# A change to a kernel

A Trainium2 kernel in raw Bass for eight cores. Each change is traced through the code before it is run; then its result is given, and at the end why.

## The inputs

From the reference program:

~~~python
kernel_name = 'mk_prb_d1_jaxref_2048_a9c745'
~~~

The reference program's inputs, by name, type and shape, before any split over the cores:

~~~text
L0_attn_x: float32 [2, 8192, 2048]
L0_attn_Wq: float32 [2048, 2048]
L0_attn_bq: float32 [2048]
L0_attn_Wk: float32 [2048, 512]
L0_attn_bk: float32 [512]
L0_attn_Wv: float32 [2048, 512]
L0_attn_bv: float32 [512]
L0_attn_Wo: float32 [2048, 2048]
L0_attn_bo: float32 [2048]
L0_ffn_wq_gate: int32 [5632, 2048]
L0_ffn_s_gate: float32 [5632]
L0_ffn_wq_up: int32 [5632, 2048]
L0_ffn_s_up: float32 [5632]
L0_ffn_wq_down: int32 [2048, 5632]
L0_ffn_s_down: float32 [2048]
~~~

## The kernel

This version passes the check below. Parts that the changes do not touch are left out, as marked.

~~~python
import collections
import contextlib
import math
import numpy as np
import concourse.bass as bass
import concourse.mybir as mybir
from concourse.bass_utils import run_bass_kernel_spmd
F32 = mybir.dt.float32
BF16 = mybir.dt.bfloat16
U8 = mybir.dt.uint8
AF = mybir.ActivationFunctionType
ALU = mybir.AluOpType
AX = mybir.AxisListType
T = 8192
D = 2048
OWN = 2048
NCH = 16
NHT = 44
NSLOT = 5
EXPS = 1.0 / math.sqrt(128.0)
LN_EPS = 1e-5
UNITS = [(s, h) for s in range(4) for h in range(16)]
PAIRS = [(u, p) for u, (s, _) in enumerate(UNITS) for p in range(8 * (s + 1))]
PAIR_NO = {up: i for i, up in enumerate(PAIRS)}
RING = [(s, g, j) for s in range(4) for g in range(4) for j in range(s + 1)]
RING_NO = {c: n for n, c in enumerate(RING)}
JOB_MM = {"T": 8, "K": 16, "V": 16, "KN": 4, "CK": 1, "Q": 16, "QN": 4, "CQ": 1, "AT": 4, "WO": 16}
JOB_COST = {"T": 2.5, "K": 16, "V": 16, "KN": 4, "CK": 1, "Q": 16, "QN": 4, "CQ": 1, "AT": 1.2, "WO": 16}
def job_order():
    jobs = []
    for r in range(NCH):
        big = [("V", r, t4) for t4 in range(4)] + [("K", r, g) for g in range(4)]
        nxt = [("T", 4 * (r + 1) + i // 2, i % 2) for i in range(8)] if r + 1 < NCH else []
        inside = [[] for _ in range(8)]
        if r == 0:
            for i in range(3):
                inside[i] = [(3, ("T", i + 1, 0)), (9, ("T", i + 1, 1))]
            for i in range(4):
                inside[4 + i] = [(4, nxt[2 * i]), (10, nxt[2 * i + 1])]
        else:
            for i, t in enumerate(nxt):
                inside[i].append((7, t))
        if r and r % 4 == 0:
            inside[0].append((13, ("QN", r // 4 - 1, 3)))
            inside[1].append((13, ("CQ", r // 4 - 1, 3)))
        elif r:
            inside[0].append((13, ("KN", r - 1, 0)))
        jobs += list(zip(big, inside))
        if r % 4 == 3:
            s = r // 4
            inside = [[] for _ in range(16)]
            inside[0].append((12, ("KN", r, 0)))
            inside[1].append((8, ("CK", s, 0)))
            for g in range(3):
                inside[4 * g + 4].append((12, ("QN", s, g)))
                inside[4 * g + 5].append((8, ("CQ", s, g)))
            jobs += [(("Q", s, h), inside[h]) for h in range(16)]
    for o in range(16):
        for s in range(3):
            inside = []
            if (o, s) == (0, 0):
                inside = [(12, ("QN", 3, 3))]
            elif (o, s) == (0, 1):
                inside = [(8, ("CQ", 3, 3))]
            jobs.append((("WO", o, s), inside))
    return jobs
# ... lines 67 to 70 left out
    at = [0]
    pending = collections.deque()
    done = set()
    def small(job):
        seq.append(("J", job, 0, JOB_MM[job[0]]))
        done.add(job)
        return JOB_COST[job[0]]
    def step_job(n, i):
        job, inside = bg[0]
# ... lines 80 to 87 left out
        at[0] = m1
# ... lines 89 to 93 left out
    def flush(job, i):
        while job not in done:
            step_job(16, i)
    def left_to(mark):
        total = 0.0
        for n, (job, inside) in enumerate(bg):
            total += (16 - (at[0] if n == 0 else 0)) * cost[job]
            total += sum(JOB_COST[j[0]] for _, j in inside)
            if job == mark:
                return total
        return 0.0
    def blocked(units_done):
        if not bg:
            return True
        job = bg[0][0]
        return job[0] == "Q" and job[1] > 0 and (job[1] - 1) * 16 + job[2] >= units_done
# ... lines 110 to 148 left out
SEQ = schedule()
JOB_NO = {}
JOB_BANK = {}
BANK_JOBS = ([], [])
# ... lines 153 to 171 left out
SEQ_END = {it[1]: x for x, it in enumerate(SEQ) if it[0] == "J" and it[3] == JOB_MM[it[1][0]]}
SEQ_AV = {it[1]: x for x, it in enumerate(SEQ) if it[0] == "AV"}
WO_LIST = [j for j in JOB_NO if j[0] == "WO"]
WO_NO = {j: n for n, j in enumerate(WO_LIST)}
ROPE_LIST = [j for j in sorted(SEQ_END, key=SEQ_END.get) if j[0] in ("K", "Q")]
ROPE_NO = {j: n for n, j in enumerate(ROPE_LIST)}
WOW_NO = {(o, 0): o for o in range(16)}
WOW_NO.update({(o, 1): 16 + o for o in range(16)})
def ring_last_pair(n):
    s, g, j = RING[n]
    return PAIR_NO[(16 * s + 4 * g + 3, 8 * j + 7)]
def ring_trigger():
    at = {}
    for n, (s, g, j) in enumerate(RING):
        x = SEQ_END[("K", 4 * j + 3, 3)]
        if n >= NSLOT:
            x = max(x, SEQ_AV[ring_last_pair(n - NSLOT)])
        at.setdefault(x, []).append(n)
    return at
RING_AT = ring_trigger()
def build_program():
    nc = bass.Bass("TRN2", target_bir_lowering=False)
    x_in = nc.dram_tensor("x_perm", [T, D], F32, kind="ExternalInput").ap()
    x_own = nc.dram_tensor("x_ownT", [16, 128, OWN], F32, kind="ExternalInput").ap()
    wq = nc.dram_tensor("wq_t", [128, 16, 2048], F32, kind="ExternalInput").ap()
    wk = nc.dram_tensor("wk_t", [128, 8192], F32, kind="ExternalInput").ap()
    wv = nc.dram_tensor("wv_t", [128, 8192], F32, kind="ExternalInput").ap()
    wo = nc.dram_tensor("wo_t", [128, 16, 2048], F32, kind="ExternalInput").ap()
    bq_t = nc.dram_tensor("bq_t", [128, 16], F32, kind="ExternalInput").ap()
    bk_t = nc.dram_tensor("bk_t", [128, 4], F32, kind="ExternalInput").ap()
    bv_t = nc.dram_tensor("bv_t", [128, 4], F32, kind="ExternalInput").ap()
    bo_t = nc.dram_tensor("bo_t", [128, 16], F32, kind="ExternalInput").ap()
    wg_d = nc.dram_tensor("wg8", [128, 44, 2048], U8, kind="ExternalInput").ap()
    wu_d = nc.dram_tensor("wu8", [128, 44, 2048], U8, kind="ExternalInput").ap()
    wd_d = nc.dram_tensor("wd8", [128, 16, 44 * 128], U8, kind="ExternalInput").ap()
    sg_t = nc.dram_tensor("sg_t", [128, 44], F32, kind="ExternalInput").ap()
    su_t = nc.dram_tensor("su_t", [128, 44], F32, kind="ExternalInput").ap()
    sd_t = nc.dram_tensor("sd_t", [128, 16], F32, kind="ExternalInput").ap()
    ktab_in = nc.dram_tensor("ktab", [16, 128, 1024], F32, kind="ExternalInput").ap()
    qtab_in = nc.dram_tensor("qtab", [4, 128, 1024], F32, kind="ExternalInput").ap()
    mask_in = nc.dram_tensor("mask", [128, 128], F32, kind="ExternalInput").ap()
    ident_in = nc.dram_tensor("ident", [128, 128], F32, kind="ExternalInput").ap()
    out = nc.dram_tensor("out", [16, 128, OWN], F32, kind="ExternalOutput").ap()
    kt_scr = nc.dram_tensor("kt_scr", [4, 128, T], BF16, kind="Internal").ap()
    v_scr = nc.dram_tensor("v_scr", [128, 64, 4, 129], BF16, kind="Internal").ap()
    xo_scr = nc.dram_tensor("xo_scr", [16, 128, OWN], BF16, kind="Internal").ap()
    ft_scr = nc.dram_tensor("ft_scr", [16, 128, OWN], BF16, kind="Internal").ap()
    acc_scr = nc.dram_tensor("acc_scr", [16, 128, OWN], F32, kind="Internal").ap()
    xo_pv = xo_scr.rearrange("a p c -> p a c")
    ft_pv = ft_scr.rearrange("a p c -> p a c")
    def at(name, off, shape, dt):
        return nc.alloc_sbuf_tensor_at(name, shape, dt, offset=off).ap()
    top = [16896]
    def take(name, shape, dt):
        size = int(np.prod(shape[1:])) * {F32: 4, BF16: 2, U8: 1}[dt]
        ap = at(name, top[0], shape, dt)
        top[0] += (size + 31) & ~31
        return ap
    R1 = top[0]
    wkb = take("wkb", [128, 8192], BF16)
    wvb = take("wvb", [128, 8192], BF16)
    xnT = [take(f"xnT{i}", [128, 16, 512], BF16) for i in range(2)]
    xb = [take(f"xb{i}", [128, D], F32) for i in range(2)]
    ktab = take("ktab_s", [128, 1024], F32)
    kb = [take(f"kb{i}", [128, 512], F32) for i in range(2)]
    R2 = top[0]
# ... lines 238 to 240 left out
    R3 = top[0]
# ... lines 242 to 248 left out
    vst = [take(f"vst{i}", [128, 4, 129], BF16) for i in range(2)]
# ... lines 250 to 252 left out
    qtab = take("qtab_s", [128, 1024], F32)
    R3_END = top[0]
    assert R2 - R1 == 90112 and R3 - R2 == 32768
    QT = R3 + NSLOT * (4096 + 4128)
    bvs = take("bvs", [128, 4], F32)
    bqs = take("bqs", [128, 16], F32)
    bks = take("bks", [128, 4], F32)
    sgs = take("sgs", [128, 44], F32)
    sus = take("sus", [128, 44], F32)
    sds = take("sds", [128, 16], F32)
    bos = take("bos", [128, 16], F32)
    ident_bf = take("ident_bf", [128, 128], BF16)
    id4 = take("id4", [4, 4], F32)
    maskb = take("maskb", [128, 2, 64], BF16)
# ... lines 267 to 273 left out
    mkrun = take("mkrun", [4, 1], F32)
    mq4 = take("mq4", [4, 1], F32)
    dgk = take("dgk", [4, 4], BF16)
    dgq = take("dgq", [4, 4], BF16)
# ... lines 278 to 285 left out
    assert top[0] <= 229376, top[0]
    xe = [at(f"xe{i}", R3 + 8192 * i, [128, D], F32) for i in range(4)]
    ident_f = at("ident_f", R3 + 32768, [128, 128], F32)
    mask_f = at("mask_f", R3 + 33280, [128, 128], F32)
    xbuf = [xb[0], xb[1]] + xe + [xb[j % 2] for j in range(6, 64)]
    feat = [at(f"feat{i}", R1 + 16384 * i, [128, 16, 512], BF16) for i in range(4)]
    ost = [at(f"ost{i}", R1 + 65536 + 2048 * i, [128, 512], F32) for i in range(3)]
# ... lines 293 to 296 left out
    FW = [QT, R3]
    wg8 = [at(f"wg8_{i}", FW[i], [128, 2048], U8) for i in range(2)]
    wu8 = [at(f"wu8_{i}", FW[i] + 2048, [128, 2048], U8) for i in range(2)]
# ... lines 300 to 302 left out
    wd8 = [at(f"wd8_{i}", R3 + 20480 + 5632 * i, [128, 44 * 128], U8) for i in range(2)]
# ... lines 304 to 307 left out
    P = nc.alloc_psum_tensor("P", [128, 4096], F32).ap()
    BK = [P[:, 512 * i: 512 * (i + 1)] for i in range(8)]
    BKH = [b.bitcast(BF16) for b in BK]
    SB = [P[:, 1024 * i: 1024 * (i + 1)].rearrange("p (t c) -> p t c", t=2) for i in range(2)]
    AVQ = P[:, 2048:2048 + 684].rearrange("p (a c) -> p a c", a=4)
    with contextlib.ExitStack() as stack:
        def sem(name):
            return stack.enter_context(nc.semaphore(name))
        s_id = sem("ident_ld")
        s_const = sem("const_ld")
        s_prep = sem("const_ready")
        s_vones = sem("v_ones")
        s_wk_ld = [sem(f"wk_ld{i}") for i in range(4)]
        s_wv_ld = [sem(f"wv_ld{i}") for i in range(4)]
        s_x_ld = [sem(f"x_ld{i}") for i in range(2)]
        s_xe_ld = [sem(f"xe_ld{i}") for i in range(4)]
# ... lines 324 to 372 left out
        def bank_of(job):
            return 6 + JOB_BANK[job][0]
        def job_done(e, job):
            b, k = JOB_BANK[job]
            e.wait_ge(s_bgmm[b], k + 1)
        def roped(e, *job):
            e.wait_ge(s_rope, ROPE_NO[job] + 1)
        def job_evicted(e, *jobs):
            for b in range(2):
                n = max([JOB_BANK[j][1] + 1 for j in jobs if JOB_BANK[j][0] == b], default=0)
                if n:
                    e.wait_ge(s_bgev[b], n)
        def x_loaded(e, j):
            if 2 <= j < 6:
                e.wait_ge(s_xe_ld[j - 2], 16)
            else:
                e.wait_ge(s_x_ld[j % 2], 16 if j < 2 else 16 * ((j - 6) // 2 + 2))
        def kv_stored(e, g, r):
            e.wait_ge(s_kst[g % 2], 16 * (2 * r + g // 2 + 1))
            e.wait_ge(s_vst[0], 32 * (r + 1))
            e.wait_ge(s_vst[1], 32 * (r + 1))
        def on_scalar(job):
            return (job[0] == "V" and job[1] < 4) or (job[0] == "T" and job[1] < 16 and job[2] == 1)
        LAST_JOBS = sorted(JOB_NO, key=JOB_NO.get)[-2:]
        NPAIR = len(PAIRS)
        EARLY = PAIR_NO[(59, 31)]
        def sync_program(e):
            e.dma_start(out=xb[0][:], in_=x_in[0:128, :]).then_inc(s_x_ld[0], 16)
            e.dma_start(out=ident_f[:], in_=ident_in[:, :]).then_inc(s_id, 16)
            for j in range(1, 6):
                e.dma_start(out=xbuf[j][:], in_=x_in[128 * j:128 * (j + 1), :]).then_inc(
                    s_x_ld[1] if j == 1 else s_xe_ld[j - 2], 16)
            e.dma_start(out=mask_f[:], in_=mask_in[:, :]).then_inc(s_const, 16)
            e.dma_start(out=bqs[:], in_=bq_t[:, :]).then_inc(s_const, 16)
            e.dma_start(out=bks[:], in_=bk_t[:, :]).then_inc(s_const, 16)
            e.dma_start(out=id4[:], in_=ident_in[0:4, 0:4]).then_inc(s_const, 16)
            e.dma_start(out=ktab[:], in_=ktab_in[0]).then_inc(s_ktab, 16)
            for j in range(6, 8):
                e.wait_ge(s_xn, j - 5)
                e.dma_start(out=xb[j % 2][:], in_=x_in[128 * j:128 * (j + 1), :]
                            ).then_inc(s_x_ld[j % 2], 16)
            e.dma_start(out=bvs[:], in_=bv_t[:, :]).then_inc(s_const, 16)
            e.dma_start(out=sgs[:], in_=sg_t[:, :]).then_inc(s_const, 16)
            e.dma_start(out=sus[:], in_=su_t[:, :]).then_inc(s_const, 16)
            e.dma_start(out=sds[:], in_=sd_t[:, :]).then_inc(s_const, 16)
            e.dma_start(out=bos[:], in_=bo_t[:, :]).then_inc(s_const, 16)
            e.dma_start(out=qtab[:], in_=qtab_in[0]).then_inc(s_qtab, 16)
            for x, it in enumerate(SEQ):
                if it[0] == "J":
                    job, m0, m1 = it[1:]
                    kind, a, b = job
                    if m1 == JOB_MM["T"] and kind == "T" and b == 0 and 8 <= a + 3 < 64:
                        e.wait_ge(s_xn, a + 2)
                        e.dma_start(out=xb[(a + 1) % 2][:],
                                    in_=x_in[(a + 3) * 128:(a + 4) * 128, :]
                                    ).then_inc(s_x_ld[(a + 1) % 2], 16)
                    if m0 == 0 and kind == "WO":
                        w = WO_NO[job]
# ... lines 431 to 438 left out
                    if m1 == JOB_MM[kind]:
                        if kind == "K":
# ... lines 441 to 444 left out
                            if b == 3 and a + 1 < NCH:
                                e.dma_start(out=ktab[:], in_=ktab_in[a + 1]).then_inc(s_ktab, 16)
                        elif kind == "V":
                            job_evicted(e, job)
# ... lines 449 to 463 left out
                        elif kind == "Q" and b == 15:
                            if a < 3:
                                roped(e, "Q", a, 15)
                                e.dma_start(out=qtab[:], in_=qtab_in[a + 1]).then_inc(s_qtab, 16)
                            else:
                                job_done(e, job)
# ... lines 470 to 488 left out
                if it == ("AV", EARLY):
                    e.wait_ge(s_s, EARLY + 1)
                    e.dma_start(out=wg8[0][:], in_=wg_d[:, 0]).then_inc(s_g_ld[0], 16)
                    e.dma_start(out=wu8[0][:], in_=wu_d[:, 0]).then_inc(s_u_ld[0], 16)
                elif it[0] == "F":
                    e.wait_ge(s_av, NPAIR)
                    e.dma_start(out=wg8[1][:], in_=wg_d[:, 1]).then_inc(s_g_ld[1], 16)
                    e.dma_start(out=wu8[1][:], in_=wu_d[:, 1]).then_inc(s_u_ld[1], 16)
                for n in RING_AT.get(x, ()):
                    s, g, j = RING[n]
                    if n >= NSLOT:
                        e.wait_ge(s_av, ring_last_pair(n - NSLOT) + 1)
                    else:
                        e.wait_ge(s_prep, 2)
                    kv_stored(e, g, 4 * j + 3)
                    e.dma_start(out=kring[n % NSLOT][:],
# ... lines 505 to 509 left out
            for F in range(2):
# ... lines 511 to 514 left out
                for ht in range(NHT):
# ... lines 516 to 518 left out
                    e.wait_ge(s_gc, n - 1)
                    e.dma_start(out=wg8[pp][:], in_=wg_d[:, ht]).then_inc(s_g_ld[pp], 16)
                    e.wait_ge(s_uc, n - 1)
                    e.dma_start(out=wu8[pp][:], in_=wu_d[:, ht]).then_inc(s_u_ld[pp], 16)
                for m in range(16 * F, 16 * F + 16):
                    o = m % 16
                    if m >= 2:
                        e.wait_ge(s_dc, m - 1)
                    e.dma_start(out=wd8[m % 2][:], in_=wd_d[:, o]).then_inc(s_d_ld[m % 2], 16)
                    if m == 6:
                        e.dma_start(out=wg8[0][:], in_=wg_d[:, 0]).then_inc(s_g_ld[0], 16)
                        e.dma_start(out=wu8[0][:], in_=wu_d[:, 0]).then_inc(s_u_ld[0], 16)
                    if m == 0:
                        for i in range(3):
# ... lines 533 to 541 left out
        def gpsimd_program(e):
            for i in range(4):
                e.dma_start(out=wvb[:, 2048 * i:2048 * (i + 1)],
                            in_=wv[:, 2048 * i:2048 * (i + 1)]).then_inc(s_wv_ld[i], 16)
            for i in range(4):
                e.dma_start(out=wkb[:, 2048 * i:2048 * (i + 1)],
                            in_=wk[:, 2048 * i:2048 * (i + 1)]).then_inc(s_wk_ld[i], 16)
            e.dma_start(out=wqb[0][:], in_=wq[:, 0]).then_inc(s_wq_ld[0], 16)
            e.dma_start(out=wqb[1][:], in_=wq[:, 1]).then_inc(s_wq_ld[1], 16)
            for i in range(2):
                e.memset(vst[i][:, :, 128:129], 1.0).then_inc(s_vones, 1)
            masked = 0
            for x, it in enumerate(SEQ):
                if it[0] == "S":
# ... lines 556 to 559 left out
                    if em >= 0:
# ... lines 561 to 563 left out
                        if masked == 0:
                            e.wait_ge(s_prep, 2)
                        masked += 1
                        e.tensor_tensor(out=ptb[i % 4][:, :, 32 * em:32 * em + 64],
                                        in0=ptb[i % 4][:, :, 32 * em:32 * em + 64],
                                        in1=maskb[:, :, :], op=ALU.mult).then_inc(s_m, 1)
                elif it[0] == "J" and it[3] == JOB_MM[it[1][0]]:
                    kind, a, b = it[1]
                    if kind == "V" and b == 3:
# ... lines 573 to 591 left out
                    elif kind == "CQ":
# ... lines 593 to 595 left out
                        e.tensor_scalar(out=ccol[:, 4 * b:4 * b + 4], in0=croot[:], scalar1=-1.0,
                                        scalar2=None, op0=ALU.mult).then_inc(s_cc, 1)
                    elif kind == "WO" and b >= 2:
                        k = WOW_NO[(a, b - 2)]
# ... lines 600 to 612 left out
        def vector_program(e):
            count = [0]
            def mark(ins):
                count[0] += 1
                ins.then_inc(s_seq, 1)
            def settle(e):
                e.wait_ge(s_seq, count[0])
# ... lines 620 to 627 left out
            def ln_stats(j):
                i = j % 2
                x_loaded(e, j)
                for k in range(4):
                    st = e.bn_stats(out=stats[i][:, k, :], in_=xbuf[j][:, 512 * k:512 * (k + 1)])
                mark(st)
                settle(e)
                e.bn_aggr(out=mv[i][:], in_=stats[i].rearrange("p a c -> p (a c)")
                          ).then_inc(s_var, 1)
            def ln_norm(j):
                i = j % 2
                e.wait_ge(s_rstd, j + 1)
                if j >= 2:
                    job_done(e, ("T", j - 2, 1))
                e.tensor_scalar(out=xnb[i][:], in0=xbuf[j][:], scalar1=mv[i][:, 0:1],
                                scalar2=rstd[i][:], op0=ALU.subtract,
                                op1=ALU.mult).then_inc(s_xn, 1)
            def cast_gate_up(n):
                pp = n % 2
                e.wait_ge(s_g_ld[pp], 16 * (n // 2 + 1))
                if n >= 2:
                    e.wait_ge(s_u, 2 * (n - 1))
                e.tensor_scalar(out=wgb[pp][:], in0=wg8[pp][:], scalar1=-128.0, scalar2=None,
                                op0=ALU.add).then_inc(s_gc, 1)
                e.wait_ge(s_u_ld[pp], 16 * (n // 2 + 1))
                e.tensor_scalar(out=wub[pp][:], in0=wu8[pp][:], scalar1=-128.0, scalar2=None,
                                op0=ALU.add).then_inc(s_uc, 1)
            def cast_down(m):
                e.wait_ge(s_d_ld[m % 2], 16 * (m // 2 + 1))
                if m >= 2:
                    e.wait_ge(s_dm, 2 * (m - 1))
                e.tensor_scalar(out=wdb[m % 2][:], in0=wd8[m % 2][:], scalar1=-128.0,
                                scalar2=None, op0=ALU.add).then_inc(s_dc, 1)
            ln_stats(0)
            e.wait_ge(s_id, 16)
            e.tensor_copy(out=ident_bf[:], in_=ident_f[:]).then_inc(s_prep, 1)
            ln_norm(0)
            ln_stats(1)
            rope_left = []
            def rope_end():
                if not rope_left:
                    return
                kind, a, b = job = rope_left.pop()
                src = kb[ROPE_NO[job] % 2]
                tab = ktab if kind == "K" else qtab
                if b == 0:
                    if kind == "K":
                        e.wait_ge(s_ktab, 16 * (a + 1))
                    else:
                        e.wait_ge(s_qtab, 16 * (a + 1))
                job_evicted(e, job)
                e.tensor_tensor(out=rb[0:64, :], in0=src[64:128, :], in1=tab[64:128, 512:1024],
                                op=ALU.mult)
                mark(e.tensor_tensor(out=rb[64:128, :], in0=src[0:64, :], in1=tab[0:64, 512:1024],
                                     op=ALU.mult))
                mark(e.tensor_tensor(out=t1[:], in0=src[:], in1=tab[:, 0:512], op=ALU.mult))
                if kind == "K":
                    n = 4 * a + b
                    if n >= 2:
                        e.wait_ge(s_kst[n % 2], 16 * (n // 2))
                    dest = ktst[n % 2][:]
                else:
                    job_done(e, job)
                    dest = qt[:, b * 512:(b + 1) * 512]
                settle(e)
                e.tensor_tensor(out=dest, in0=t1[:], in1=rb[:], op=ALU.add
                                ).then_inc(s_rope, 1)
                if kind == "K":
                    if a and b == 0:
                        job_done(e, ("QN", a // 4 - 1, 3) if a % 4 == 0 else ("KN", a - 1, 0))
                elif b == 0:
                    job_done(e, ("KN", 4 * a + 3, 0))
                elif b % 4 == 0:
                    job_done(e, ("QN", a, b // 4 - 1))
                roped(e, kind, a, b)
                e.tensor_tensor(out=sqb[b % 4][:], in0=dest, in1=dest, op=ALU.mult
                                ).then_inc(s_ksq if kind == "K" else s_qsq, 1)
            for x, it in enumerate(SEQ):
                if it[0] == "AV":
# ... lines 707 to 749 left out
                elif kind in ("K", "Q"):
                    if kind == "K" and a == 0 and b == 0:
                        e.wait_ge(s_const, 144)
                        e.tensor_copy(out=maskb[:, :, :],
                                      in_=mask_f.rearrange("p (t c) -> p t c", t=2)
                                      ).then_inc(s_prep, 1)
                    rope_end()
                    rope_left.append(job)
# ... lines 758 to 765 left out
                elif kind == "KN":
                    job_done(e, job)
                    e.reduce_max(out=mk4[:], in_=P[0:4, 512 * bank:512 * (bank + 1)],
                                 axis=AX.X).then_inc(free, 1)
                    job_evicted(e, job)
                    mark(e.tensor_tensor(out=mkrun[:], in0=mkrun[:], in1=mk4[:], op=ALU.max))
                    settle(e)
                    e.tensor_scalar(out=dgk[:], in0=id4[:], scalar1=mkrun[:, 0:1], scalar2=None,
# ... lines 774 to 777 left out
                elif kind == "QN":
                    job_done(e, job)
                    e.reduce_max(out=mq4[:], in_=P[0:4, 512 * bank:512 * (bank + 1)],
                                 axis=AX.X).then_inc(free, 1)
                    job_evicted(e, job)
                    e.tensor_scalar(out=dgq[:], in0=id4[:], scalar1=mq4[:, 0:1], scalar2=None,
# ... lines 784 to 793 left out
                elif kind == "AT":
                    if a == 0:
                        e.wait_ge(s_const, 144)
# ... lines 797 to 807 left out
                    e.tensor_scalar(out=dest, in0=BKH[bank][:, 0:512], scalar1=bvs[:, g:g + 1],
                                    scalar2=None, op0=ALU.add).then_inc(free, 1)
                    rope_end()
                elif kind == "WO":
# ... lines 812 to 854 left out
        def scalar_program(e):
            def root(j):
                e.wait_ge(s_var, j + 1)
                e.activation(out=lnv[:], in_=mv[j % 2][:, 1:2], func=AF.Ln, bias=eps_c[:]
                             ).then_inc(s_lnv, 1)
                e.wait_ge(s_lnv, j + 1)
                e.activation(out=rstd[j % 2][:], in_=lnv[:], func=AF.Exp, scale=-0.5
                             ).then_inc(s_rstd, 1)
            root(0)
            for x, it in enumerate(SEQ):
# ... lines 865 to 867 left out
                if it[0] == "J" and it[3] == JOB_MM[it[1][0]] and it[1][0] == "CQ":
                    n = 4 * it[1][1] + it[1][2]
                    job_evicted(e, it[1])
                    e.activation(out=cln[:], in_=csq[n % 2][:], func=AF.Ln).then_inc(s_cln, 1)
                    e.wait_ge(s_cln, n + 1)
                    if n:
# ... lines 874 to 876 left out
                if it[0] == "S":
# ... lines 878 to 886 left out
                    e.activation(out=ptb[i % 4][:, :, c0:512], in_=SB[i % 2][:, :, c0:512],
                                 func=AF.Exp, scale=EXPS, bias=ccol[:, h:h + 1]).then_inc(s_p, 1)
                elif it[0] == "J" and it[3] == JOB_MM[it[1][0]]:
                    kind, a, b = job = it[1]
                    bank = bank_of(job)
                    free = s_bgev[bank - 6]
                    if kind in ("K", "Q"):
                        n = ROPE_NO[job]
                        bias = bks[:, b:b + 1] if kind == "K" else bqs[:, b:b + 1]
                        if n == 0:
                            e.wait_ge(s_const, 144)
# ... lines 898 to 902 left out
                    elif kind == "T" and on_scalar(job):
# ... lines 904 to 908 left out
                        e.activation(out=xnT[r % 2][:, 8 * b:8 * b + 8,
                                                    (a % 4) * 128:(a % 4 + 1) * 128],
                                     in_=BKH[bank].rearrange("p (a c) -> p a c", a=8),
                                     func=AF.Identity).then_inc(free, 1)
                    elif kind == "V" and on_scalar(job):
                        n = 4 * a + b
                        if n == 0:
                            e.wait_ge(s_vones, 2)
                        if n >= 2:
                            e.wait_ge(s_vst[b % 2], 16 * (n // 2))
                        job_done(e, job)
                        e.activation(out=vst[b % 2][:, :, 0:128],
                                     in_=BK[bank].rearrange("p (g c) -> p g c", g=4),
                                     func=AF.Identity).then_inc(free, 1)
            for n in range(2 * NHT):
                ht = n % NHT
                for tc in range(2):
# ... lines 926 to 928 left out
                    e.activation(out=fgo[2 * (n % 2) + tc][:], in_=BK[4 * (n % 2) + tc],
                                 func=AF.Silu, scale=sgs[:, ht:ht + 1]).then_inc(s_gs, 1)
        def tensor_program(e):
            def gate_up(F, ht):
# ... lines 933 to 952 left out
                for tc in range(2):
# ... lines 954 to 958 left out
                    umm.then_inc(s_u, 1)
            e.wait_ge(s_prep, 1)
            masked = 0
            for x, it in enumerate(SEQ):
# ... lines 963 to 1005 left out
                else:
# ... lines 1007 to 1012 left out
                    if m0 == 0:
# ... lines 1014 to 1017 left out
                        elif kind == "KN":
# ... lines 1019 to 1039 left out
                    for m in range(m0, m1):
# ... lines 1041 to 1046 left out
                        elif kind == "K":
                            if a == 0 and m % 4 == 0:
                                e.wait_ge(s_wk_ld[m // 4], 16)
                            mm = e.matmul(out=BK[bank], lhsT=wkb[:, 512 * m + b * 128:512 * m + (b + 1) * 128],
                                          rhs=xnT[a % 2][:, m, :], start=first, stop=last)
                        elif kind == "V":
                            if a == 0 and m % 4 == 0:
                                e.wait_ge(s_wv_ld[m // 4], 16)
# ... lines 1055 to 1109 left out
_ROPE_BASE = 1000000.0
def _rope_tables(positions):
    inv = 1.0 / _ROPE_BASE ** (np.arange(0, 64, dtype=np.float64) * 2.0 / 128.0)
    ang = inv[:, None] * np.asarray(positions, dtype=np.float64)[None, :]
    cos, sin = np.cos(ang), np.sin(ang)
    return np.concatenate([np.concatenate([cos, cos], axis=0),
                           np.concatenate([sin, -sin], axis=0)], axis=1).astype(np.float32)
def host_inmaps(L0_attn_x, L0_attn_Wq, L0_attn_bq, L0_attn_Wk, L0_attn_bk,
# ... lines 1118 to 1122 left out
    wk = np.asarray(L0_attn_Wk, dtype=np.float32)
    wv = np.asarray(L0_attn_Wv, dtype=np.float32)
    wo = np.asarray(L0_attn_Wo, dtype=np.float32)
    bq = np.asarray(L0_attn_bq, dtype=np.float32)
    bk = np.asarray(L0_attn_bk, dtype=np.float32)
    bv = np.asarray(L0_attn_bv, dtype=np.float32)
    bo = np.asarray(L0_attn_bo, dtype=np.float32)
# ... lines 1130 to 1132 left out
    sg = np.asarray(L0_ffn_s_gate, dtype=np.float32)
    su = np.asarray(L0_ffn_s_up, dtype=np.float32)
    sd = np.asarray(L0_ffn_s_down, dtype=np.float32)
    def tiled(w):
        return np.ascontiguousarray(
            w.reshape(16, 128, 16, 128).transpose(1, 2, 0, 3)).reshape(128, 16, 2048)
    wgH = np.ascontiguousarray(
        wg.astype(np.uint8).reshape(44, 128, 16, 128).transpose(3, 0, 2, 1)).reshape(128, 44, 2048)
    wuH = np.ascontiguousarray(
        wu.astype(np.uint8).reshape(44, 128, 16, 128).transpose(3, 0, 2, 1)).reshape(128, 44, 2048)
    wdH = np.ascontiguousarray(
        wd.astype(np.uint8).reshape(16, 128, 44, 128).transpose(3, 0, 2, 1)).reshape(128, 16, 5632)
    wqH, woH = tiled(wq), tiled(wo)
    wkH = np.ascontiguousarray(wk.reshape(16, 128, 512).transpose(1, 0, 2)).reshape(128, 8192)
    wvH = np.ascontiguousarray(wv.reshape(16, 128, 512).transpose(1, 0, 2)).reshape(128, 8192)
    bq_t = np.ascontiguousarray(bq.reshape(16, 128).T)
    bk_t = np.ascontiguousarray(bk.reshape(4, 128).T)
    bv_t = np.ascontiguousarray(bv.reshape(4, 128).T)
    bo_t = np.ascontiguousarray(bo.reshape(16, 128).T)
    sg_t = np.ascontiguousarray(sg.reshape(44, 128).T)
    su_t = np.ascontiguousarray(su.reshape(44, 128).T)
    sd_t = np.ascontiguousarray(sd.reshape(16, 128).T)
    ident = np.eye(128, dtype=np.float32)
    in_maps = []
    for cid in range(8):
# ... lines 1158 to 1161 left out
        ktab = np.stack([_rope_tables(perm[512 * r:512 * (r + 1)]) for r in range(16)])
        qpos = 4 * np.arange(OWN) + c
        qtab = np.stack([_rope_tables(qpos[512 * s:512 * (s + 1)]) for s in range(4)])
        allowed = (local[:, None] <= 4 * np.arange(32)[None, :] + c).astype(np.float32)
        one, zero = np.ones((128, 32), np.float32), np.zeros((128, 32), np.float32)
        mask = np.concatenate([allowed, one, zero, allowed], axis=1)
        in_maps.append(dict(
            x_perm=np.ascontiguousarray(x[b][perm]),
            x_ownT=np.ascontiguousarray(x[b, c::4].T).reshape(16, 128, OWN),
            wq_t=wqH, wk_t=wkH, wv_t=wvH, wo_t=woH, bq_t=bq_t, bk_t=bk_t, bv_t=bv_t, bo_t=bo_t,
            wg8=wgH, wu8=wuH, wd8=wdH, sg_t=sg_t, su_t=su_t, sd_t=sd_t,
            ktab=ktab, qtab=qtab, mask=mask, ident=ident,
        ))
    return in_maps
def kernel(**inputs):
    in_maps = host_inmaps(**inputs)
    nc = build_program()
    res = run_bass_kernel_spmd(nc, in_maps, core_ids=list(range(8)))
    full = np.empty((2, T, D), dtype=np.float32)
    for cid in range(8):
        b, c = cid // 4, cid % 4
        full[b, c::4] = np.asarray(res.results[cid]["out"]).reshape(D, OWN).T
    return full
# ... lines 1185 to 1188 left out
~~~

## The check

Each version is built for the chip and then run in the instruction-level simulator with its race detector on. The run must end, and the outputs must be finite and agree with the reference within bounds. A version can fail by a data race, a semaphore race, a deadlock, NaN or inf, wrong values, a read of memory that it has not written, or a refusal by the build. The simulator fills memory that was never written with NaN and refuses most reads of bytes that still belong to an earlier tile.

## Change 1, to the kernel above

~~~diff
--- before.py
+++ after.py
@@ -29,32 +29,41 @@
 def job_order():
     jobs = []
     for r in range(NCH):
-        big = [("V", r, t4) for t4 in range(4)] + [("K", r, g) for g in range(4)]
         nxt = [("T", 4 * (r + 1) + i // 2, i % 2) for i in range(8)] if r + 1 < NCH else []
-        inside = [[] for _ in range(8)]
+        vs = [(("V", r, i), []) for i in range(4)]
+        ks = [(("K", r, i), []) for i in range(4)]
         if r == 0:
+            big = vs + ks
             for i in range(3):
-                inside[i] = [(3, ("T", i + 1, 0)), (9, ("T", i + 1, 1))]
+                vs[i][1].extend([(3, ("T", i + 1, 0)), (9, ("T", i + 1, 1))])
             for i in range(4):
-                inside[4 + i] = [(4, nxt[2 * i]), (10, nxt[2 * i + 1])]
+                ks[i][1].extend([(4, nxt[2 * i]), (10, nxt[2 * i + 1])])
+        elif r % 4 == 0:
+            s = r // 4 - 1
+            qs = [(("Q", s, h), []) for h in range(16)]
+            big = [x for pair in zip(vs, qs) for x in pair] + qs[4:] + ks
+            for t, (_, inside) in zip(nxt, vs + ks):
+                inside.append((7, t))
+            vs[0][1].append((13, ("KN", r - 1, 0)))
+            qs[1][1].append((8, ("CK", s, 0)))
+            for g in range(3):
+                qs[4 * g + 4][1].append((12, ("QN", s, g)))
+                qs[4 * g + 5][1].append((8, ("CQ", s, g)))
+            ks[0][1].append((13, ("QN", s, 3)))
+            ks[1][1].append((13, ("CQ", s, 3)))
         else:
-            for i, t in enumerate(nxt):
-                inside[i].append((7, t))
-        if r and r % 4 == 0:
-            inside[0].append((13, ("QN", r // 4 - 1, 3)))
-            inside[1].append((13, ("CQ", r // 4 - 1, 3)))
-        elif r:
-            inside[0].append((13, ("KN", r - 1, 0)))
-        jobs += list(zip(big, inside))
-        if r % 4 == 3:
-            s = r // 4
-            inside = [[] for _ in range(16)]
-            inside[0].append((12, ("KN", r, 0)))
-            inside[1].append((8, ("CK", s, 0)))
-            for g in range(3):
-                inside[4 * g + 4].append((12, ("QN", s, g)))
-                inside[4 * g + 5].append((8, ("CQ", s, g)))
-            jobs += [(("Q", s, h), inside[h]) for h in range(16)]
+            big = [x for pair in zip(vs, ks) for x in pair]
+            for t, (_, inside) in zip(nxt, big):
+                inside.append((7, t))
+            ks[0][1].append((13, ("KN", r - 1, 0)))
+        jobs += big
+    qs = [(("Q", 3, h), []) for h in range(16)]
+    qs[0][1].append((12, ("KN", 15, 0)))
+    qs[1][1].append((8, ("CK", 3, 0)))
+    for g in range(3):
+        qs[4 * g + 4][1].append((12, ("QN", 3, g)))
+        qs[4 * g + 5][1].append((8, ("CQ", 3, g)))
+    jobs += qs
     for o in range(16):
         for s in range(3):
             inside = []
@@ -197,20 +206,13 @@
     wk = nc.dram_tensor("wk_t", [128, 8192], F32, kind="ExternalInput").ap()
     wv = nc.dram_tensor("wv_t", [128, 8192], F32, kind="ExternalInput").ap()
     wo = nc.dram_tensor("wo_t", [128, 16, 2048], F32, kind="ExternalInput").ap()
-    bq_t = nc.dram_tensor("bq_t", [128, 16], F32, kind="ExternalInput").ap()
-    bk_t = nc.dram_tensor("bk_t", [128, 4], F32, kind="ExternalInput").ap()
-    bv_t = nc.dram_tensor("bv_t", [128, 4], F32, kind="ExternalInput").ap()
-    bo_t = nc.dram_tensor("bo_t", [128, 16], F32, kind="ExternalInput").ap()
+    cst_in = nc.dram_tensor("cst", [128, 148], F32, kind="ExternalInput").ap()
     wg_d = nc.dram_tensor("wg8", [128, 44, 2048], U8, kind="ExternalInput").ap()
     wu_d = nc.dram_tensor("wu8", [128, 44, 2048], U8, kind="ExternalInput").ap()
     wd_d = nc.dram_tensor("wd8", [128, 16, 44 * 128], U8, kind="ExternalInput").ap()
-    sg_t = nc.dram_tensor("sg_t", [128, 44], F32, kind="ExternalInput").ap()
-    su_t = nc.dram_tensor("su_t", [128, 44], F32, kind="ExternalInput").ap()
-    sd_t = nc.dram_tensor("sd_t", [128, 16], F32, kind="ExternalInput").ap()
     ktab_in = nc.dram_tensor("ktab", [16, 128, 1024], F32, kind="ExternalInput").ap()
     qtab_in = nc.dram_tensor("qtab", [4, 128, 1024], F32, kind="ExternalInput").ap()
-    mask_in = nc.dram_tensor("mask", [128, 128], F32, kind="ExternalInput").ap()
-    ident_in = nc.dram_tensor("ident", [128, 128], F32, kind="ExternalInput").ap()
+    idm_in = nc.dram_tensor("idm", [128, 256], F32, kind="ExternalInput").ap()
     out = nc.dram_tensor("out", [16, 128, OWN], F32, kind="ExternalOutput").ap()
     kt_scr = nc.dram_tensor("kt_scr", [4, 128, T], BF16, kind="Internal").ap()
     v_scr = nc.dram_tensor("v_scr", [128, 64, 4, 129], BF16, kind="Internal").ap()
@@ -254,15 +256,10 @@
     R3_END = top[0]
     assert R2 - R1 == 90112 and R3 - R2 == 32768
     QT = R3 + NSLOT * (4096 + 4128)
-    bvs = take("bvs", [128, 4], F32)
-    bqs = take("bqs", [128, 16], F32)
-    bks = take("bks", [128, 4], F32)
-    sgs = take("sgs", [128, 44], F32)
-    sus = take("sus", [128, 44], F32)
-    sds = take("sds", [128, 16], F32)
-    bos = take("bos", [128, 16], F32)
+    cst = take("cst_s", [128, 148], F32)
+    bqs, bks, bvs, bos = cst[:, 0:16], cst[:, 16:20], cst[:, 20:24], cst[:, 24:40]
+    sgs, sus, sds, id4 = cst[:, 40:84], cst[:, 84:128], cst[:, 128:144], cst[0:4, 144:148]
     ident_bf = take("ident_bf", [128, 128], BF16)
-    id4 = take("id4", [4, 4], F32)
     maskb = take("maskb", [128, 2, 64], BF16)
     onehot = take("onehot", [128, 4, 4], BF16)
     ones4 = take("ones4", [4, 128], BF16)
@@ -285,8 +282,9 @@
     ccol = take("ccol", [128, 16], F32)
     assert top[0] <= 229376, top[0]
     xe = [at(f"xe{i}", R3 + 8192 * i, [128, D], F32) for i in range(4)]
-    ident_f = at("ident_f", R3 + 32768, [128, 128], F32)
-    mask_f = at("mask_f", R3 + 33280, [128, 128], F32)
+    idm_f = at("idm_f", R3 + 32768, [128, 256], F32)
+    WST = [QT, QT + 8192, QT + 16384, R2, R2 + 8192, R2 + 16384, QT, QT + 8192]
+    wst = [at(f"wst{i}", WST[i], [128, 2048], F32) for i in range(8)]
     xbuf = [xb[0], xb[1]] + xe + [xb[j % 2] for j in range(6, 64)]
     feat = [at(f"feat{i}", R1 + 16384 * i, [128, 16, 512], BF16) for i in range(4)]
     ost = [at(f"ost{i}", R1 + 65536 + 2048 * i, [128, 512], F32) for i in range(3)]
@@ -317,8 +315,8 @@
         s_const = sem("const_ld")
         s_prep = sem("const_ready")
         s_vones = sem("v_ones")
-        s_wk_ld = [sem(f"wk_ld{i}") for i in range(4)]
-        s_wv_ld = [sem(f"wv_ld{i}") for i in range(4)]
+        s_wst = [sem(f"wkv_ld{i}") for i in range(6)]
+        s_wkv = sem("wkv_cast")
         s_x_ld = [sem(f"x_ld{i}") for i in range(2)]
         s_xe_ld = [sem(f"xe_ld{i}") for i in range(4)]
         s_ktab = sem("ktab_ld")
@@ -398,24 +396,31 @@
         EARLY = PAIR_NO[(59, 31)]
         def sync_program(e):
             e.dma_start(out=xb[0][:], in_=x_in[0:128, :]).then_inc(s_x_ld[0], 16)
-            e.dma_start(out=ident_f[:], in_=ident_in[:, :]).then_inc(s_id, 16)
-            for j in range(1, 6):
+            e.dma_start(out=idm_f[:], in_=idm_in[:, :]).then_inc(s_id, 16)
+            def load_wkv(i):
+                src = wv if i < 4 else wk
+                e.dma_start(out=wst[i][:], in_=src[:, 2048 * (i % 4):2048 * (i % 4 + 1)]
+                            ).then_inc(s_wst[i % 6], 16)
+            def load_x(j):
                 e.dma_start(out=xbuf[j][:], in_=x_in[128 * j:128 * (j + 1), :]).then_inc(
-                    s_x_ld[1] if j == 1 else s_xe_ld[j - 2], 16)
-            e.dma_start(out=mask_f[:], in_=mask_in[:, :]).then_inc(s_const, 16)
-            e.dma_start(out=bqs[:], in_=bq_t[:, :]).then_inc(s_const, 16)
-            e.dma_start(out=bks[:], in_=bk_t[:, :]).then_inc(s_const, 16)
-            e.dma_start(out=id4[:], in_=ident_in[0:4, 0:4]).then_inc(s_const, 16)
+                    s_xe_ld[j - 2] if 2 <= j < 6 else s_x_ld[j % 2], 16)
+            for i in range(4):
+                load_wkv(i)
+            load_x(1)
+            load_wkv(4)
+            load_x(2)
+            e.dma_start(out=cst[:], in_=cst_in[:, :]).then_inc(s_const, 16)
+            load_wkv(5)
+            load_x(3)
             e.dma_start(out=ktab[:], in_=ktab_in[0]).then_inc(s_ktab, 16)
+            for i in range(6, 8):
+                e.wait_ge(s_wkv, i - 5)
+                load_wkv(i)
+            load_x(4)
+            load_x(5)
             for j in range(6, 8):
                 e.wait_ge(s_xn, j - 5)
-                e.dma_start(out=xb[j % 2][:], in_=x_in[128 * j:128 * (j + 1), :]
-                            ).then_inc(s_x_ld[j % 2], 16)
-            e.dma_start(out=bvs[:], in_=bv_t[:, :]).then_inc(s_const, 16)
-            e.dma_start(out=sgs[:], in_=sg_t[:, :]).then_inc(s_const, 16)
-            e.dma_start(out=sus[:], in_=su_t[:, :]).then_inc(s_const, 16)
-            e.dma_start(out=sds[:], in_=sd_t[:, :]).then_inc(s_const, 16)
-            e.dma_start(out=bos[:], in_=bo_t[:, :]).then_inc(s_const, 16)
+                load_x(j)
             e.dma_start(out=qtab[:], in_=qtab_in[0]).then_inc(s_qtab, 16)
             for x, it in enumerate(SEQ):
                 if it[0] == "J":
@@ -540,16 +545,11 @@
             e.wait_ge(s_out[0], 512)
             e.wait_ge(s_out[1], 512)
         def gpsimd_program(e):
-            for i in range(4):
-                e.dma_start(out=wvb[:, 2048 * i:2048 * (i + 1)],
-                            in_=wv[:, 2048 * i:2048 * (i + 1)]).then_inc(s_wv_ld[i], 16)
-            for i in range(4):
-                e.dma_start(out=wkb[:, 2048 * i:2048 * (i + 1)],
-                            in_=wk[:, 2048 * i:2048 * (i + 1)]).then_inc(s_wk_ld[i], 16)
+            for i in range(2):
+                e.memset(vst[i][:, :, 128:129], 1.0).then_inc(s_vones, 1)
+            e.wait_ge(s_wkv, 6)
             e.dma_start(out=wqb[0][:], in_=wq[:, 0]).then_inc(s_wq_ld[0], 16)
             e.dma_start(out=wqb[1][:], in_=wq[:, 1]).then_inc(s_wq_ld[1], 16)
-            for i in range(2):
-                e.memset(vst[i][:, :, 128:129], 1.0).then_inc(s_vones, 1)
             masked = 0
             for x, it in enumerate(SEQ):
                 if it[0] == "S":
@@ -569,7 +569,9 @@
                                         in1=maskb[:, :, :], op=ALU.mult).then_inc(s_m, 1)
                 elif it[0] == "J" and it[3] == JOB_MM[it[1][0]]:
                     kind, a, b = it[1]
-                    if kind == "V" and b == 3:
+                    if kind == "K" and b == 3:
+                        if a == 0:
+                            e.wait_ge(s_wkv, 8)
                         job_evicted(e, *[("T", 4 * a + t, hf) for t in range(4) for hf in range(2)])
                         if a % 4 == 0 and a:
                             job_done(e, ("Q", a // 4 - 1, 15))
@@ -660,7 +662,7 @@
                                 scalar2=None, op0=ALU.add).then_inc(s_dc, 1)
             ln_stats(0)
             e.wait_ge(s_id, 16)
-            e.tensor_copy(out=ident_bf[:], in_=ident_f[:]).then_inc(s_prep, 1)
+            e.tensor_copy(out=ident_bf[:], in_=idm_f[:, 0:128]).then_inc(s_prep, 1)
             ln_norm(0)
             ln_stats(1)
             rope_left = []
@@ -749,9 +751,9 @@
                         ln_stats(j + 2)
                 elif kind in ("K", "Q"):
                     if kind == "K" and a == 0 and b == 0:
-                        e.wait_ge(s_const, 144)
+                        e.wait_ge(s_const, 16)
                         e.tensor_copy(out=maskb[:, :, :],
-                                      in_=mask_f.rearrange("p (t c) -> p t c", t=2)
+                                      in_=idm_f[:, 128:256].rearrange("p (t c) -> p t c", t=2)
                                       ).then_inc(s_prep, 1)
                     rope_end()
                     rope_left.append(job)
@@ -770,7 +772,7 @@
                     job_evicted(e, job)
                     mark(e.tensor_tensor(out=mkrun[:], in0=mkrun[:], in1=mk4[:], op=ALU.max))
                     settle(e)
-                    e.tensor_scalar(out=dgk[:], in0=id4[:], scalar1=mkrun[:, 0:1], scalar2=None,
+                    e.tensor_scalar(out=dgk[:], in0=id4, scalar1=mkrun[:, 0:1], scalar2=None,
                                     op0=ALU.mult).then_inc(s_dgk, 1)
                 elif kind == "CK":
                     job_done(e, job)
@@ -780,7 +782,7 @@
                     e.reduce_max(out=mq4[:], in_=P[0:4, 512 * bank:512 * (bank + 1)],
                                  axis=AX.X).then_inc(free, 1)
                     job_evicted(e, job)
-                    e.tensor_scalar(out=dgq[:], in0=id4[:], scalar1=mq4[:, 0:1], scalar2=None,
+                    e.tensor_scalar(out=dgq[:], in0=id4, scalar1=mq4[:, 0:1], scalar2=None,
                                     op0=ALU.mult).then_inc(s_dgq, 1)
                 elif kind == "CQ":
                     job_done(e, job)
@@ -793,7 +795,7 @@
                                     op1=ALU.max).then_inc(free, 1)
                 elif kind == "AT":
                     if a == 0:
-                        e.wait_ge(s_const, 144)
+                        e.wait_ge(s_const, 16)
                     job_done(e, job)
                     g = a % 16 // 4
                     if a >= 48:
@@ -860,7 +862,13 @@
                 e.wait_ge(s_lnv, j + 1)
                 e.activation(out=rstd[j % 2][:], in_=lnv[:], func=AF.Exp, scale=-0.5
                              ).then_inc(s_rstd, 1)
+            def cast_wkv(i):
+                e.wait_ge(s_wst[i % 6], 16 * (i // 6 + 1))
+                dest = wvb if i < 4 else wkb
+                e.activation(out=dest[:, 2048 * (i % 4):2048 * (i % 4 + 1)], in_=wst[i][:],
+                             func=AF.Identity).then_inc(s_wkv, 1)
             root(0)
+            cast_wkv(0)
             for x, it in enumerate(SEQ):
                 if it[0] == "J" and it[2] == 0 and it[1][0] == "T" and it[1][2] == 0 \
                         and it[1][1] + 1 < 64:
@@ -894,7 +902,7 @@
                         n = ROPE_NO[job]
                         bias = bks[:, b:b + 1] if kind == "K" else bqs[:, b:b + 1]
                         if n == 0:
-                            e.wait_ge(s_const, 144)
+                            e.wait_ge(s_const, 16)
                         if n >= 2:
                             e.wait_ge(s_rope, n - 1)
                         job_done(e, job)
@@ -910,6 +918,9 @@
                                                     (a % 4) * 128:(a % 4 + 1) * 128],
                                      in_=BKH[bank].rearrange("p (a c) -> p a c", a=8),
                                      func=AF.Identity).then_inc(free, 1)
+                        if a == 0:
+                            for i in range(1, 4):
+                                cast_wkv(i)
                     elif kind == "V" and on_scalar(job):
                         n = 4 * a + b
                         if n == 0:
@@ -920,6 +931,8 @@
                         e.activation(out=vst[b % 2][:, :, 0:128],
                                      in_=BK[bank].rearrange("p (g c) -> p g c", g=4),
                                      func=AF.Identity).then_inc(free, 1)
+                        if a == 0:
+                            cast_wkv(4 + b)
             for n in range(2 * NHT):
                 ht = n % NHT
                 for tc in range(2):
@@ -1015,6 +1028,9 @@
                             e.wait_ge(s_xn, a + 1)
                         elif kind == "V":
                             job_evicted(e, ("T", 4 * a + b, 0), ("T", 4 * a + b, 1))
+                        elif kind == "K" and b == 0:
+                            job_evicted(e, *[("T", 4 * a + t, hf)
+                                             for t in range(4) for hf in range(2)])
                         elif kind == "KN":
                             e.wait_ge(s_ksq, 4 * (a + 1))
                         elif kind == "CK":
@@ -1046,12 +1062,12 @@
                                              identity=ident_bf[:])
                         elif kind == "K":
                             if a == 0 and m % 4 == 0:
-                                e.wait_ge(s_wk_ld[m // 4], 16)
+                                e.wait_ge(s_wkv, 5 + m // 4)
                             mm = e.matmul(out=BK[bank], lhsT=wkb[:, 512 * m + b * 128:512 * m + (b + 1) * 128],
                                           rhs=xnT[a % 2][:, m, :], start=first, stop=last)
                         elif kind == "V":
                             if a == 0 and m % 4 == 0:
-                                e.wait_ge(s_wv_ld[m // 4], 16)
+                                e.wait_ge(s_wkv, 1 + m // 4)
                             mm = e.matmul(out=BK[bank], lhsT=xnT[a % 2][:, m, b * 128:(b + 1) * 128],
                                           rhs=wvb[:, 512 * m:512 * (m + 1)], start=first, stop=last)
                         elif kind in ("KN", "QN"):
@@ -1145,14 +1161,11 @@
     wqH, woH = tiled(wq), tiled(wo)
     wkH = np.ascontiguousarray(wk.reshape(16, 128, 512).transpose(1, 0, 2)).reshape(128, 8192)
     wvH = np.ascontiguousarray(wv.reshape(16, 128, 512).transpose(1, 0, 2)).reshape(128, 8192)
-    bq_t = np.ascontiguousarray(bq.reshape(16, 128).T)
-    bk_t = np.ascontiguousarray(bk.reshape(4, 128).T)
-    bv_t = np.ascontiguousarray(bv.reshape(4, 128).T)
-    bo_t = np.ascontiguousarray(bo.reshape(16, 128).T)
-    sg_t = np.ascontiguousarray(sg.reshape(44, 128).T)
-    su_t = np.ascontiguousarray(su.reshape(44, 128).T)
-    sd_t = np.ascontiguousarray(sd.reshape(16, 128).T)
     ident = np.eye(128, dtype=np.float32)
+    cst = np.ascontiguousarray(np.concatenate(
+        [bq.reshape(16, 128).T, bk.reshape(4, 128).T, bv.reshape(4, 128).T, bo.reshape(16, 128).T,
+         sg.reshape(44, 128).T, su.reshape(44, 128).T, sd.reshape(16, 128).T, ident[:, 0:4]],
+        axis=1))
     in_maps = []
     for cid in range(8):
         b, c = cid // 4, cid % 4
@@ -1164,13 +1177,13 @@
         qtab = np.stack([_rope_tables(qpos[512 * s:512 * (s + 1)]) for s in range(4)])
         allowed = (local[:, None] <= 4 * np.arange(32)[None, :] + c).astype(np.float32)
         one, zero = np.ones((128, 32), np.float32), np.zeros((128, 32), np.float32)
-        mask = np.concatenate([allowed, one, zero, allowed], axis=1)
+        mask = np.concatenate([ident, allowed, one, zero, allowed], axis=1)
         in_maps.append(dict(
             x_perm=np.ascontiguousarray(x[b][perm]),
             x_ownT=np.ascontiguousarray(x[b, c::4].T).reshape(16, 128, OWN),
-            wq_t=wqH, wk_t=wkH, wv_t=wvH, wo_t=woH, bq_t=bq_t, bk_t=bk_t, bv_t=bv_t, bo_t=bo_t,
-            wg8=wgH, wu8=wuH, wd8=wdH, sg_t=sg_t, su_t=su_t, sd_t=sd_t,
-            ktab=ktab, qtab=qtab, mask=mask, ident=ident,
+            wq_t=wqH, wk_t=wkH, wv_t=wvH, wo_t=woH, cst=cst,
+            wg8=wgH, wu8=wuH, wd8=wdH,
+            ktab=ktab, qtab=qtab, idm=mask,
         ))
     return in_maps
 def kernel(**inputs):
~~~

### Trace

1. Hunks in order.
- `job_order`: for `r % 4` in 1..3, V and K alternate. For r = 4, 8, 12 the Q jobs of s = r/4 - 1 interleave with V, ahead of K. KN, CK, QN and CQ are re-placed. Q of s = 3 follows r = 15.
- DRAM inputs: seven small tensors plus ident and mask become `cst` [128,148] and `idm` [128,256].
- SBUF: `cst_s` is sliced into bqs..id4; `idm_f` is at R3+32768; eight `wst` views lie over QT and R2.
- Semaphores: `s_wst[6]` and `s_wkv` replace `s_wk_ld` and `s_wv_ld`.
- sync: f32 weight loads, new order. gpsimd: memsets first, `wait_ge(s_wkv, 6)` before wqb, and the V b=3 block moves to K b=3.
- vector: idm slices, const threshold 144 to 16. scalar: `cast_wkv`. tensor: T waits at K b=0, weight waits on `s_wkv`. host: packing.

2. Constants. Widths are 16+4+4+16+44+44+16+4 = 148. The host order bq, bk, bv, bo, sg, su, sd, `ident[:, 0:4]` matches slices 0, 16, 20, 24, 40, 84, 128, 144. `cst[0:4, 144:148]` is therefore the 4x4 identity. idm is 128+32+32+32+32 = 256 wide, and columns 128:256 keep the old mask layout. Space falls from 672 to 608 bytes.

3. Does the mask copy have its data? `s_const` now has one DMA, giving 16. The mask arrives on `s_id`, and vector executed `e.wait_ge(s_id, 16)` before `ident_bf`, so both halves of idm_f have landed. Ring loads over R3 still wait for `s_prep` 2. id4 and bvs readers on vector follow its K(0,0) wait of 16; scalar waits 16 at n == 0.

4. Staging. wst0 and wst6 share QT; wst1 and wst7 share QT+8192. Load 6 waits `s_wkv` 1, load 7 waits 2, so casts 0 and 1 have finished reading. On `s_wst[0]` the second DMA is issued only after cast 0, which itself waited 16; cast 6 waits 32. No two DMAs of one semaphore are in flight. The Trainium skill's DMA page says only the full 16 per DMA means landed; each threshold is that full count. The loads are f32 to f32, so the sync queue needs no cast, which that page reserves for SWDGE. The Identity activation writes bf16 in SBUF, legal for ScalarE.

5. Overlap with other buffers. QT = R3+41120; xe ends at R3+32768 and idm_f at R3+33792, both below. wst3..5 cover R2 to R2+24576. The wqb loads wait for 6 casts, and the moved gpsimd block waits for 8. The qt writes (16384 bytes by its slices) come after K(0,*), whose matmuls already needed 8 casts. Could wst2, ending at QT+24576, touch `vst`, which gpsimd memsets at once, or could xnb lie in the first 24576 bytes of R2? The allocation line of xnb and those ahead of `vst` are left out. R1 sums without xnb: 32768+32768+16384+4096+4096 = 90112. The overlap can be neither shown nor excluded from print.

6. Startup cycle? Sync issues x0, idm, wkv0..3, x1, wkv4, x2, cst, wkv5, x3 and ktab freely, then waits for cast 0. Scalar runs `root(0)` (x0 only), then cast 0. Load 7 needs cast 1, which follows T(0,1)'s eviction on scalar. That needs root(1), whose x1 is already issued, and T(0,1), which needs xn 1 and ident. None of them needs x4 or x5. Then casts 2 and 3 run.

7. Weight waits on tensor. V(0,0) at m = 0, 4, 8, 12 waits 1, 2, 3, 4. Casts 1..3 sit after T(0,1), before any eviction belonging to V(0,0)'s inner T jobs. Cast 4+b follows V(0,b)'s eviction: 5, 6, 7, 8. K(0,0) waits 5, 6, 7, 8 at m = 0, 4, 8, 12, all after V(0,3) has been issued. V evictions need `s_vones` 2, and the memsets now precede gpsimd's wait for 6, so that wait cannot hold them. The V store on sync follows loads 6 and 7, which need only casts 0 and 1. The startup has no cycle.

8. Does K(r,0), now second, read unfinished xnT? It reads all 512 columns while V(r,1..3) have not yet waited. The added `job_evicted` covers all eight T of chunk r. T(4r+3,1) sits in the last job of r-1, so it is earlier in SEQ. K(r,1..3) follow on the same queue.

9. Squares. The rope of K(a,0) waits KN(a-1), which is now at m = 13 of K(a,0) itself and so done before the rope is taken up. For a = 4 it waits QN(0,3), at 13 of K(4,0). Q(0,0) waits KN(3), at 13 of V(4,0), before it. Q(3,0) waits KN(15), at 12 of Q(3,0). Q(s,4) waits QN(s,0), inside Q(s,4). All of these are earlier in SEQ than the rope. CK(s) in Q(s,1) follows KN(4s+3) and precedes KN(4s+4), which is in K(4s+5,0), so the maximum fed to CK is unchanged.

10. Does anything call `rope_end` before KN? Between K(r-1,3) and KN(r-1) there is still a T at m = 7 of V(r,0), for every r below 15. For KN(15) the distance is the old one for Q(3,0). Vector's lines for those items are left out, so the call is not visible; the distances did not shrink.

11. Stores. Can sync stop at K(15,0)'s rope while vector waits for a V store? V(15,1) is n = 61 and needs store 59, V(14,3), issued earlier. V(15,3) needs V(15,1)'s store, which follows rope K(15,0), taken up at latest at K(15,1), earlier. On scalar V(1,3), n = 7, needs 48, i.e. V(1,1)'s store, behind rope K(1,0), already taken at K(1,1). No cycle. Ring triggers use K(4j+3,3), still last in its chunk, and `kv_stored` counts 32(r+1) remain full counts.

12. gpsimd's moved block. At a = 4 it waits Q(0,15). At the old V(4,3) position that would now precede Q(0,3..15); at K(4,3) all Q of s = 0 are before it. Q(s,0) follows K(4s+3,3), so all four chunk blocks come before it. Its body is partly left out; every visible wait points backwards.

13. Scheduler. `blocked` holds Q(s,h) until unit (s-1,h) is done, and does not depend on Q being contiguous. CQ(s,3) now lies in K(r,1), reached by `flush`, with no next-s Q before it. SEQ_END, ROPE_NO and banks are recomputed from SEQ. Inner positions ascend: 7 then 13.

14. Weighing. No printed line produces a fault. The riskiest new accesses are the staging views over R2 and QT; their reuse closes by `wait_ge(s_wkv, i - 5)`, `wait_ge(s_wkv, 6)` and `wait_ge(s_wkv, 8)`. The exact neighbours of wst2 and wst3..5 stay unseen. The early K read closes by the new `job_evicted`. The forecast is a pass, with the remaining doubt on the hidden layout and schedule lines.

Verdict before the run: it passes the check (chance of passing: 85 in 100).

### Result

The version passed the check. It also gave the right result on a Trainium2 chip.

## Why change 1 passed

A near version deadlocked:

~~~text
DeadlockException: Deadlock detected!
simulate(): machine quiescent with 5 timeline(s) still parked — deadlock:
  Core 0: PL waits for ACT, ACT waits for PL.
  Core 0: PL is stuck at I-1738 (EventSemaphore, just before kernel.py:549): wkv_cast (Sem110) is 4 and must be >= 6. ACT I-8016 (Activation, kernel.py:868) would add 1, but comes 4 instructions after I-8012, where ACT is stuck; 3 more instructions would add to it.
  Core 0: ACT is stuck at I-8012 (EventSemaphore, just before kernel.py:931): v_ones (Sem103) is 0 and must be >= 2. PL I-1741 (Memset, kernel.py:552) would add 1, but comes 3 instructions after I-1738, where PL is stuck; 1 more instruction would add to it.
[cut]
~~~

From that version to this one:

~~~diff
--- before.py
+++ after.py
@@ -546,9 +546,9 @@
             e.wait_ge(s_out[1], 512)
         def gpsimd_program(e):
+            for i in range(2):
+                e.memset(vst[i][:, :, 128:129], 1.0).then_inc(s_vones, 1)
             e.wait_ge(s_wkv, 6)
             e.dma_start(out=wqb[0][:], in_=wq[:, 0]).then_inc(s_wq_ld[0], 16)
             e.dma_start(out=wqb[1][:], in_=wq[:, 1]).then_inc(s_wq_ld[1], 16)
-            for i in range(2):
-                e.memset(vst[i][:, :, 128:129], 1.0).then_inc(s_vones, 1)
             masked = 0
             for x, it in enumerate(SEQ):
~~~

The easiest place to break was the start of `gpsimd_program`. Gpsimd now waits `e.wait_ge(s_wkv, 6)` before the wqb loads, and `s_wkv` rises only through scalar's `cast_wkv`. Cast 0 and casts 1 to 3 come before any V eviction, which gives 4. Casts 4 to 7 each follow a V(0,b) eviction through `cast_wkv(4 + b)`, and the first of those evictions needs `e.wait_ge(s_vones, 2)`. Only gpsimd's two `vst` memsets raise `s_vones`. In this version both memsets are issued before gpsimd's wait, so scalar can pass, evict V(0,0) and V(0,1), and reach 6.

The near version puts the memsets behind that wait. Its message shows the closed pair: PL stuck with `wkv_cast` at 4 and needing 6, ACT stuck with `v_ones` at 0 and needing 2, each raised only by instructions behind the other's wait. The lines that differ are those two memset lines. The deciding rule comes from the code and the message: an engine queue does not pass its own wait, so an increment behind the wait cannot help to meet it. The chip run gave the right result as well.

The trace in hindsight. The forecast was right. Step 7 decided it: "the memsets now precede gpsimd's wait for 6, so that wait cannot hold them", with 4 casts before the first V eviction and 5 to 8 after V(0,0) to V(0,3). The near version's 4 of 6 and 0 of 2 agree with that count. Step 5 left open whether the staging views touch `vst` or other unseen neighbours; the passing run and the right chip result show no such harm. Steps 10, 12 and 13 rested partly on left-out vector, gpsimd and schedule lines; the run met no deadlock or race there.

To carry over. When a wait on another engine's progress is added at the head of an in-order queue, list every increment issued behind it and check that the other engine needs none of them to reach the awaited count.
